# A change to a kernel

A Trainium2 kernel in Tile. Each change is traced through the code before it is run; then its result is given, and at the end why.

## The inputs

From the reference program:

~~~python
kernel_name = 'mk_macaron_d2_jaxref_r4_8c5c6d'
~~~

The reference program's inputs, by name, type and shape:

~~~text
L0_attn_x: float32 [8, 512, 256]
L0_attn_wq: float32 [256, 256]
L0_attn_wk: float32 [256, 256]
L0_attn_wv: float32 [256, 256]
L0_attn_in_proj_w: float32 [768, 256]
L0_attn_in_proj_b: float32 [768]
L0_attn_out_w: float32 [256, 256]
L0_attn_out_b: float32 [256]
L0_ffn_Wg: float32 [256, 8]
L0_ffn_W1: float32 [8, 256, 1024]
L0_ffn_b1: float32 [8, 1024]
L0_ffn_W2: float32 [8, 1024, 256]
L0_ffn_b2: float32 [8, 256]
L1_attn_w_q: float32 [16, 256, 64]
L1_attn_w_k: float32 [16, 256, 64]
L1_attn_w_v: float32 [16, 256, 64]
L1_attn_w_o: float32 [1024, 256]
L1_ffn_gate_w: float32 [16, 256]
L1_ffn_w1: float32 [16, 256, 128]
L1_ffn_w2: float32 [16, 128, 256]
L1_ffn_w3: float32 [16, 256, 128]
L1_ffn_ws1: float32 [256, 256]
L1_ffn_ws2: float32 [256, 256]
L1_ffn_ws3: float32 [256, 256]
~~~

## The kernel

This version passes the check below. Parts that the changes do not touch are left out, as marked.

~~~python
from contextlib import ExitStack
import numpy as np
import concourse.bass as bass
import concourse.tile as tile
from concourse import mybir
from concourse.masks import make_identity
F32 = mybir.dt.float32
BF16 = mybir.dt.bfloat16
I32 = mybir.dt.int32
AF = mybir.ActivationFunctionType
ALU = mybir.AluOpType
AX = mybir.AxisListType
# ... lines 13 to 19 left out
TT = NT // P
DC = D // P
QT = S // P
# ... lines 23 to 25 left out
ST = K0 // P
# ... lines 27 to 39 left out
class Kernel:
# ... lines 41 to 46 left out
        self.late = self.wide = None
# ... lines 48 to 73 left out
        self.same = const.tile([P, P], F32, name="same")
# ... lines 75 to 84 left out
        self.before = const.tile([P, P], F32, name="before")
# ... lines 86 to 90 left out
    def clear(self, zero, part, parts):
        a, b = SLOTS * part // parts, SLOTS * (part + 1) // parts
        for rows in (self.slots_d, self.ys_d):
            rows = rows.rearrange("(j p) d -> p j d", p=P)
            self.nc.sync.dma_start(out=rows[:, a:b, :], in_=bc(zero, 1, b - a))
# ... lines 96 to 124 left out
    def ln_apply(self, stats, g, xn, xnT, psum, tag, bufs):
        nc = self.nc
        mv, rstd = stats
        for i in range(QT):
            t = g * QT + i
            nc.vector.tensor_scalar(
                xn[:, i, :], self.x[:, t, :], mv[:, t, 0:1], rstd[:, t : t + 1],
                ALU.subtract, ALU.mult,
            )
        for c in range(DC):
            tp = psum.tile([P, CH], F32, name="tp", tag=tag, bufs=bufs)
            for i in range(QT):
                nc.tensor.transpose(tp[:, i * P : i * P + P], xn[:, i, c * P : c * P + P], self.ident)
            self.evict(xnT[:, c, :], tp, c)
    def evict(self, out, in_, n):
        if n % 2:
            self.nc.scalar.copy(out, in_)
        else:
            self.nc.vector.tensor_copy(out, in_)
    def ffn0(self, n, beside):
        with ExitStack() as ctx:
            E = mybir.EngineType
            with self.tc.manual_schedule(engines={E.PE, E.DVE, E.Activation, E.Pool}):
                self._ffn0(ctx, n, beside)
    def _ffn0(self, ctx, n, beside):
        nc, tc, w = self.nc, self.tc, self.w
        pool = ctx.enter_context(tc.tile_pool(name=f"f0_{n}", bufs=1))
        work = ctx.enter_context(tc.tile_pool(name=f"f0w_{n}", bufs=2))
        psum = ctx.enter_context(tc.tile_pool(name=f"f0p_{n}", bufs=2, space=PSUM))
# ... lines 154 to 159 left out
        J = TT // 2
# ... lines 161 to 170 left out
        lg = psum.tile([P, TT, E0], F32, name="lg", tag="rt", bufs=1)
        stats = mv, rstd = self.ln_tiles(pool)
        xns, xnTs = {}, {}
        def rows(g):
            xn = xns[g] = work.tile([P, QT, D], F32, name="xn", bufs=3)
            for i in range(QT):
                t = g * QT + i
                (nc.vector, nc.gpsimd)[i % 2].tensor_scalar(
                    xn[:, i, :], self.x[:, t, :], mv[:, t, 0:1], rstd[:, t : t + 1], ALU.subtract, ALU.mult
                )
            nc.sync.dma_start(out=xn_rows[:, g * QT : g * QT + QT, 0:D], in_=xn)
        def columns(g):
            xnT = xnTs[g] = work.tile([P, DC, CH], F32, name="xnT", bufs=2)
            for c in range(DC):
                tp = psum.tile([P, CH], F32, name="tp", tag="tp")
                for i in range(QT):
                    nc.tensor.transpose(tp[:, i * P : i * P + P], xns[g][:, i, c * P : c * P + P], self.ident)
                nc.scalar.copy(xnT[:, c, :], tp)
        def logits(g):
            for i in range(QT):
                for c in range(DC):
                    nc.tensor.matmul(
                        lg[:, g * QT + i, :], lhsT=xnTs[g][:, c, i * P : i * P + P], rhs=wg[:, c, :],
                        start=(c == 0), stop=(c == DC - 1),
                    )
# ... lines 196 to 205 left out
        for g in range(TT // QT):
            if g % 2 == 0 and g < 6:
                self.ln_range(pool, stats, (g // 2 + 1) * 8, 8)
            rows(g)
            columns(g)
            if g > 0:
                logits(g - 1)
        wts = weights(0)
        sigmoid(0, 24)
        logits(TT // QT - 1)
# ... lines 216 to 240 left out
            at = work.tile([P, 1], F32, name="at", bufs=4)
# ... lines 242 to 253 left out
                at = work.tile([P, 1], F32, name="at", bufs=4)
# ... lines 255 to 259 left out
        at = search(high, lower_bits)
# ... lines 261 to 263 left out
        at = search(vals, lambda: None)
# ... lines 265 to 273 left out
        more = psum.tile([P, 2], F32, name="more", tag="psI", bufs=1)
        total(more[:, 0:1], self.same, sums[:, 0:1])
        total(more[:, 1:2], self.before, sums[:, 1:2])
# ... lines 277 to 279 left out
        nc.vector.tensor_copy(lim, more[:, 1:2])
        nc.vector.tensor_scalar(lim, more[:, 0:1], lim[:, 0:1], -1.0, ALU.add, ALU.mult)
# ... lines 282 to 305 left out
        def indices(e):
# ... lines 307 to 311 left out
            two = work.tile([P, 2, J, 2 * ST], BF16, name="two")
            nc.vector.tensor_tensor(two[:, :, :, 0:ST], hot, bc(self.bands, 3, ST), ALU.mult)
            nc.vector.tensor_scalar(two[:, :, :, ST:], hot, self.lanes[:, 0:1], None, ALU.mult)
            ps = psum.tile([P, 2 * ST], F32, name="psI", tag="psI", bufs=1)
            for k in range(4):
# ... lines 317 to 321 left out
                for i in range(8):
                    nc.tensor.matmul(
                        ps, lhsT=hot_lo[:, i, :], rhs=two[:, c, j0 + i, :],
# ... lines 325 to 388 left out
        for e in range(E0):
# ... lines 390 to 393 left out
            if e == E0 // 2:
                beside()
# ... lines 396 to 405 left out
    def reload(self, groups):
        rows = self.acc_d.rearrange("(t p) d -> p t d", p=P)
        for g in groups:
            ts = slice(g * QT, g * QT + QT)
            self.nc.sync.dma_start(out=self.x[:, ts, :], in_=rows[:, ts, :])
    def attn0_weights(self, pool):
        nc, w = self.nc, self.w
        def load(name, cols):
            t = pool.tile([P, DC, cols], F32, name=f"{name}_sb")
            nc.sync.dma_start(out=t, in_=w[name].rearrange("(c p) o -> p c o", p=P))
            return t
        first = [load(x, D) for x in ("wqT", "wkT", "wvT")]
# ... lines 418 to 421 left out
        second = [load(x, D) for x in ("wqiT", "wkiT")]
# ... lines 423 to 428 left out
    def _attn0(self, ctx, weights):
        nc, tc, w = self.nc, self.tc, self.w
        pool = ctx.enter_context(tc.tile_pool(name="a0", bufs=1))
        work = ctx.enter_context(tc.tile_pool(name="a0w", bufs=2))
        psum = ctx.enter_context(tc.tile_pool(name="a0p", bufs=1, space=PSUM))
# ... lines 434 to 485 left out
        def based(b):
            rows = self.x[:, b * QT : b * QT + QT, :]
            nc.gpsimd.tensor_tensor(rows, rows, bc(bo, 1, QT), ALU.add)
        def normal(b):
            def run():
                mv, rstd = stats
                st = seq[b] = {}
                xn = st["xn"] = work.tile([P, QT, D], F32, name="xn", bufs=1)
                st["xnT"] = work.tile([P, DC, CH], F32, name="xnT")
                for i in range(QT):
                    t = b * QT + i
                    nc.vector.tensor_scalar(
                        xn[:, i, :], self.x[:, t, :], mv[:, t, 0:1], rstd[:, t : t + 1],
                        ALU.subtract, ALU.mult,
                    )
                if b > 1:
                    based(b)
            return run
        def turned(b, c):
            def run():
                st = seq[b]
                tp = bank("tp")
                for i in range(QT):
                    nc.tensor.transpose(
                        tp[:, i * P : i * P + P], st["xn"][:, i, c * P : c * P + P], self.ident
                    )
                nc.scalar.copy(st["xnT"][:, c, :], tp)
            return run
        def rope(b, n, c):
            def run():
# ... lines 516 to 523 left out
                nc.scalar.copy(raw, pp)
                engine = nc.vector if b == 0 and n == 0 else nc.gpsimd
                if engine is nc.vector:
# ... lines 527 to 539 left out
            return run
        def value(b, i):
            def run():
                st = seq[b]
                if i == 0:
                    st["v"] = work.tile([P, QT, H0, 32], F32, name="v")
                    nc.gpsimd.memset(st["v"][:, :, :, HD0:], 1.0)
                pp = bank("pv")[:, :D]
                for k in range(DC):
                    nc.tensor.matmul(
                        pp, lhsT=st["rope", 2][:, k, i * P : i * P + P], rhs=wvi[:, k, :],
                        start=(k == 0), stop=(k == DC - 1),
                    )
                nc.scalar.copy(st["v"][:, i, :, :HD0], pp.rearrange("p (h d) -> p h d", h=H0))
            return run
        def sides(b, m, a):
            def run():
                st = seq[b]
                pq = bank("pq")
                for k in range(DC):
                    nc.tensor.matmul(
                        pq, lhsT=second[a][:, k, m * P : m * P + P], rhs=st["rope", a][:, k, :],
                        start=(k == 0), stop=(k == DC - 1),
                    )
                t = work.tile([P, CH], F32, name=f"qk{a}", bufs=1)
                nc.scalar.activation(
                    t, pq, AF.Identity, bias=bqk[:, a, m : m + 1], scale=(1.0 / HD0**0.5, 1.0)[a]
                )
                for u in range(2):
                    n = NC * b + 2 * m + u
                    ch = chunk.setdefault(n, {})
                    to = ch[a] = wide[n % 6][a]
                    for h in range(4):
                        nc.sync.dma_start(
                            out=to[32 * h : 32 * h + HD0, :],
                            in_=t[(4 * u + h) * HD0 : (4 * u + h + 1) * HD0, :],
                        )
            return run
        def side(b, i):
            def run():
                o = seq[b]["o"]
                tp = psum.tile([P, DC, P], F32, name="tpo", tag="m", bufs=1)
                for c in range(DC):
                    nc.tensor.transpose(tp[:, c, :], o[:, i, c * P : c * P + P], self.ident)
                oT = seq[b]["oT", i] = work.tile([P, DC, P], F32, name="oT")
                nc.scalar.copy(oT, tp)
            return run
        def out(b, i):
            def run():
                t = b * QT + i
                yp = psum.tile([P, D], F32, name="yp", tag="m", bufs=1)
                for c in range(DC):
                    nc.tensor.matmul(
                        yp, lhsT=seq[b]["oT", i][:, c, :], rhs=wo[:, c, :], start=(c == 0), stop=(c == DC - 1)
                    )
                nc.vector.tensor_tensor(self.x[:, t, :], self.x[:, t, :], yp, ALU.add)
            return run
# ... lines 597 to 616 left out
        def lower(n):
            if n >= N:
                return None
            def run():
                tp = psum.tile([P, CH], F32, name="tpm", tag="m", bufs=1)
                for qt in range(QT):
                    nc.tensor.transpose(
                        tp[:, qt * P : qt * P + P], tops[n % 3][:, qt].rearrange("p h d -> p (h d)"), self.ident
                    )
                q = chunk[n][2] = work.tile([P, CH], F32, name="qm")
                nc.vector.tensor_tensor(q, chunk[n][0], tp, ALU.subtract)
            return run
# ... lines 629 to 644 left out
        def products(n, kt):
# ... lines 646 to 655 left out
            if kt == QT - 1:
                zs = ch["zs"] = work.tile([P, CH], F32, name="zs")
                nc.scalar.copy(zs, ch["z"])
        def divide(n):
            if n < 0:
                return None
            def run():
                b, c = divmod(n, NC)
                if c == 0:
                    seq[b]["o"] = work.tile([P, QT, D], F32, name="o")
                tp = psum.tile([P, CH], F32, name="tpz", tag="m", bufs=1)
                for qt in range(QT):
                    nc.tensor.transpose(
                        tp[:, qt * P : qt * P + P], chunk[n]["zs"][:, qt * P : qt * P + P], self.ident
                    )
                tz = work.tile([P, QT, 4, 32], F32, name="tz", bufs=1)
                nc.scalar.copy(tz.rearrange("p q h d -> p (q h d)"), tp)
                rec = work.tile([P, QT, 4], F32, name="rec", bufs=3)
                nc.vector.reciprocal(rec, tz[:, :, :, HD0])
                nc.gpsimd.tensor_tensor(
                    seq[b]["o"][:, :, 4 * c * HD0 : 4 * (c + 1) * HD0].rearrange("p q (h d) -> p q h d", h=4),
                    tz[:, :, :, :HD0], bc(rec, 3, HD0), ALU.mult,
                )
            return run
# ... lines 680 to 707 left out
        def do(*units):
            for unit in units:
                if unit is not None:
                    unit()
        E = mybir.EngineType
        with tc.manual_schedule(engines={E.PE, E.DVE, E.Activation}):
# ... lines 714 to 734 left out
            for g in range(G):
                n, kt = divmod(g, QT)
                b, half = divmod(g // 8, 2)
                if g % 8 == 0:
                    units = (first_half, second_half)[half](b)
# ... lines 740 to 747 left out
                one, two = units[g % 8]
# ... lines 749 to 751 left out
                do(one)
# ... lines 753 to 759 left out
                do(two)
# ... lines 761 to 764 left out
    def attn1_weights(self, got):
        w = self.w
        if got is None:
# ... lines 768 to 773 left out
    def attn1(self, weights, beside, after):
        with ExitStack() as ctx:
            self._attn1(ctx, weights, beside, after)
    def _attn1(self, ctx, weights, beside, after):
        nc, tc, w = self.nc, self.tc, self.w
        pool = ctx.enter_context(tc.tile_pool(name="a1", bufs=1, reuse_waits="tile"))
        work = ctx.enter_context(tc.tile_pool(name="a1w", bufs=2, reuse_waits="tile"))
        psum = ctx.enter_context(tc.tile_pool(name="a1p", bufs=1, space=PSUM, reuse_waits="tile"))
# ... lines 782 to 787 left out
        def prepare(b):
            st = seq[b] = {"z": []}
            def norm(c):
                def run():
                    mv, rstd = stats
                    if c == 0:
                        if b in (0, 3, 5):
                            self.ln_range(pool, stats, b * QT, {0: 3, 3: 2, 5: 3}[b] * QT)
                        st["xn"] = work.tile([P, QT, D], F32, name="xn", bufs=1)
                        st["xnT"] = work.tile([P, DC, CH], F32, name="xnT")
                        for i in range(QT):
                            t = b * QT + i
                            nc.vector.tensor_scalar(
                                st["xn"][:, i, :], self.x[:, t, :], mv[:, t, 0:1], rstd[:, t : t + 1],
                                ALU.subtract, ALU.mult,
                            )
                        rows = self.x[:, b * QT : b * QT + QT, :]
                        nc.gpsimd.tensor_tensor(rows, rows, st["xn"], ALU.add)
                    tp = psum.tile([P, CH], F32, name="tpn", tag="m", bufs=3)
                    for i in range(QT):
                        nc.tensor.transpose(
                            tp[:, i * P : i * P + P], st["xn"][:, i, c * P : c * P + P], self.ident
                        )
                    self.evict(st["xnT"][:, c, :], tp, c)
                return run
            def value(i, h):
                def run():
                    if i == 0:
                        st["v", h] = work.tile([P, QT, CH], F32, name="v", bufs=3)
                    pp = psum.tile([P, CH], F32, name="pv", tag="m", bufs=3)
                    for k in range(DC):
                        nc.tensor.matmul(
                            pp, lhsT=st["xnT"][:, k, i * P : i * P + P], rhs=wv[:, k, h * CH : h * CH + CH],
                            start=(k == 0), stop=(k == DC - 1),
                        )
                    nc.vector.tensor_copy(st["v", h][:, i, :], pp)
                return run
# ... lines 825 to 827 left out
        def heads(n):
            b, c = divmod(n, NC)
            ch = chunk[n] = {}
            def side(a):
                def run():
                    pp = psum.tile([P, CH], F32, name="pq", tag="m", bufs=3)
                    for k in range(DC):
                        nc.tensor.matmul(
                            pp, lhsT=(wq, wk)[a][:, k, c * P : c * P + P], rhs=seq[b]["xnT"][:, k, :],
                            start=(k == 0), stop=(k == DC - 1),
                        )
                    t = ch[a] = work.tile([P, CH], F32, name=f"qk{a}", bufs=3)
                    if a == 0:
                        nc.scalar.mul(t, pp, 1.0 / DK1**0.5)
                    else:
                        nc.vector.tensor_copy(t, pp)
                return run
# ... lines 845 to 879 left out
        def products(n):
            b, c = divmod(n, NC)
            ch = chunk[n]
            def run():
                zp = psum.tile([P, CH], F32, name="zp", tag="z", bufs=1)
                for k in range(QT):
                    for j in range(2):
                        h, at = divmod((2 * c + j) * DK1, CH)
                        nc.tensor.matmul(
                            zp[DK1 * j : DK1 * j + DK1, :], lhsT=seq[b]["v", h][:, k, at : at + DK1],
                            rhs=ch["eT"][:, j, k, :], start=(k == 0), stop=(k == QT - 1),
                        )
                rec = work.tile([P, QT, 2], F32, name="rec", bufs=3)
                nc.vector.reciprocal(rec, ch["sums"])
                wide = work.tile([P, QT, 2, DK1], F32, name="wide", bufs=1)
                nc.gpsimd.tensor_copy(wide, bc(rec, 3, DK1))
                ch["wide"], ch["zp"] = wide, zp
            def scale():
# ... lines 898 to 903 left out
                nc.scalar.copy(rs, rp)
# ... lines 905 to 907 left out
            return [run, scale]
        def project(b):
            def out(i):
                def run():
                    t = b * QT + i
                    yp = psum.tile([P, D], F32, name="yp", tag="m", bufs=3)
                    for c in range(NC):
                        nc.tensor.matmul(
                            yp, lhsT=seq[b]["z"][c][:, i * P : i * P + P], rhs=wo[:, c, :],
                            start=(c == 0), stop=(c == NC - 1),
                        )
                    nc.vector.tensor_tensor(self.x[:, t, :], self.x[:, t, :], yp, ALU.add)
                return run
# ... lines 921 to 926 left out
        steps = after.routing(0, front.lg, front.pool, row_psum, lambda: None)
        groups = after.parts[0] // QT
        def ahead(n):
            i = n - (NC * groups + 2)
            if i == 0:
                front.stats()
            elif 1 <= i <= groups:
                return front.units(i - 1, row_psum)
            elif groups < i:
                advance(steps, 6)
            return []
        with tc.manual_schedule(engines={mybir.EngineType.PE, mybir.EngineType.Pool}):
            for piece in prepare(0) + heads(0) + heads(1):
# ... lines 940 to 942 left out
            coming = prepare(1)
            for n in range(N):
                b, c = divmod(n, NC)
                if c == 0:
                    coming = prepare(b + 1) if b + 1 < B else []
# ... lines 948 to 953 left out
                for half in range(2):
# ... lines 955 to 959 left out
                    if half == 0 and n > 0:
                        for _ in range(min(TOPK, len(beside))):
                            beside.pop(0)(behind)
                    t = 2 * n + half - 2 * N + after.parts[0]
# ... lines 964 to 980 left out
    def topk(self, pool, vals, n, k, hots):
# ... lines 982 to 985 left out
        for r in range(k):
            m = pool.tile([P, T], F32, name="m", bufs=2)
            nc.vector.tensor_reduce(m, left, AX.X, ALU.max)
            yield
# ... lines 990 to 992 left out
            yield
# ... lines 994 to 996 left out
            yield
            if r < k - 1:
                nc.vector.scalar_tensor_tensor(left, hots[:, r], -2.0, left, ALU.mult, ALU.add)
class Grouped:
    def __init__(self, k, n, parts):
        self.k, self.n, self.parts = k, n, parts
        last = len(parts) - 1
        self.base = [sum(parts[:h]) for h in range(last + 2)]
# ... lines 1005 to 1008 left out
        self.closed = [0] + [sum(h <= g for h, _ in order) for g in range(last)]
# ... lines 1010 to 1015 left out
        self.groups = []
        for at, (h, j) in enumerate(order):
            g = self.groups[-1] if self.groups else None
            if g and g[0] == h and g[1] + g[2] == j and g[2] < 4 and at not in self.ready:
                g[2] += 1
            else:
                self.groups.append([h, j, 1])
        late = k.late
        self.slot = late.tile([P, TOPK, TT], I32, name="slot", bufs=2)
# ... lines 1025 to 1027 left out
        self.rest = late.tile([P, E1], F32, name="rest")
        self.ends = late.tile([P, 2], F32, name="ends")
        self.ended = late.tile([P, 2, len(parts)], F32, name=f"ended{len(parts)}")
        self.stats = k.ln_tiles(late)
        self.sent, self.of_part = [], [[] for _ in parts]
        self.got, self.y = [], {}
        self.stored = []
    def rows(self, engine, out, t):
        mv, rstd = self.stats
        engine.tensor_scalar(
            out, self.k.x[:, t, :], mv[:, t, 0:1], rstd[:, t : t + 1], ALU.subtract, ALU.mult
        )
    def send(self, h, t, row):
        nc, tc = self.k.nc, self.k.tc
        at = self.base[h] + t
        for r in range(TOPK):
# ... lines 1044 to 1048 left out
            before = self.sent[-4:-3]
# ... lines 1050 to 1052 left out
            tc.declare_no_dep(inst, group=f"read{self.n}", reason="rows of other tiles")
            tc.add_to_no_dep_group(f"slots{self.n}", inst)
            self.sent.append(inst)
            self.of_part[h].append(inst)
    def routing(self, h, lg, pool, row_psum, then):
        k, nc = self.k, self.k.nc
        HT = self.parts[h]
# ... lines 1060 to 1068 left out
        yield
# ... lines 1070 to 1074 left out
        yield from k.topk(pool, best, N_GROUPS, TOPK_GROUPS, gh)
        nc.vector.tensor_tensor(gh[:, 0], gh[:, 0], gh[:, 1], ALU.add)
        masked = pool.tile([P, HT, E1], F32, name="masked")
        nc.vector.tensor_tensor(
            masked.rearrange("p t (g j) -> p (t g) j", g=N_GROUPS), grouped,
            bc(gh[:, 0].rearrange("p t g -> p (t g)"), 2, GS), ALU.mult,
        )
        yield
        hots = pool.tile([P, TOPK, HT, E1], F32, name="hots")
        yield from k.topk(pool, masked, E1, TOPK, hots)
        chosen = pool.tile([P, E1, HT], F32, name="chosen")
        view = chosen.rearrange("p e t -> p t e")
        nc.vector.tensor_tensor(view, hots[:, 0], hots[:, 1], ALU.add)
        nc.vector.tensor_tensor(view, view, hots[:, 2], ALU.add)
        yield
        nc.vector.tensor_tensor(view, view, hots[:, 3], ALU.add)
        flat = "p e t -> p (e t)"
        carry = pool.tile([P, E1, HT], F32, name="masked")
        nc.vector.memset(carry, 1.0)
        nc.vector.memset(carry[:, :, 0:1], 0.0)
        yield
        yield
        pb = row_psum(E1 * HT)
        nc.tensor.matmul(pb, lhsT=k.ones, rhs=chosen.rearrange(flat), start=True, stop=True)
        at = pool.tile([P, E1, HT], F32, name=f"left{E1}")
        nc.vector.tensor_tensor_scan(at.rearrange(flat), carry.rearrange(flat), pb, 0.0, ALU.mult, ALU.add)
        count = pool.tile([P, E1], I32, name="count")
        nc.vector.tensor_copy(count, at[:, :, HT - 1])
        nc.vector.tensor_tensor(at.rearrange(flat), at.rearrange(flat), pb, ALU.subtract)
        pa = row_psum(E1 * HT)
        nc.tensor.matmul(pa, lhsT=k.tri, rhs=chosen.rearrange(flat), start=True, stop=True)
        def small(name, dtype=F32, cols=E1):
            return pool.tile([P, cols], dtype, name=name)
        over_i, over, tiles = small("over_i", I32), small("over"), small("tiles")
        nc.vector.tensor_scalar(over_i, count, P - 1, None, ALU.bitwise_and)
        nc.vector.tensor_scalar(count, count, 7, None, ALU.arith_shift_right)
        nc.vector.tensor_copy(tiles, count)
        nc.vector.tensor_copy(over, over_i)
        yield
        full = small("full")
        first = 0.0 if h == 0 else self.ends[:, 0:1]
        nc.vector.tensor_tensor_scan(full, k.ones[:, 0:E1], tiles, first, ALU.mult, ALU.add)
        begin, limit, jump = small("begin"), small("limit"), small("jump")
        nc.vector.tensor_tensor(begin, full, tiles, ALU.subtract)
        nc.vector.tensor_scalar(begin, begin, float(P), None, ALU.mult)
        nc.vector.tensor_scalar(limit, tiles, float(P), None, ALU.mult)
        if h == 0:
            nc.vector.scalar_tensor_tensor(jump, k.iota[:, 0:E1], -1.0, full, ALU.mult, ALU.subtract)
            nc.vector.tensor_scalar(jump, jump, float(SLOTS - 1), float(P), ALU.add, ALU.mult)
        else:
            nc.vector.scalar_tensor_tensor(jump, self.rest, 1.0, full, ALU.add, ALU.subtract)
            nc.vector.scalar_tensor_tensor(jump, jump, float(P), self.free, ALU.mult, ALU.subtract)
        nc.vector.tensor_tensor(at.rearrange(flat), at.rearrange(flat), pa, ALU.add)
        yield
        jumps = [(limit, jump)]
        if h > 0:
            limit, jump, more, other = small("limit2"), small("jump2"), small("more"), small("other")
            nc.vector.tensor_tensor(limit, jumps[0][0], self.free, ALU.add)
            nc.vector.tensor_tensor(more, over, self.free, ALU.is_ge)
            nc.vector.tensor_tensor_scan(other, k.ones[:, 0:E1], more, self.ends[:, 1:2], ALU.mult, ALU.add)
            nc.vector.scalar_tensor_tensor(jump, other, -1.0, self.rest, ALU.mult, ALU.subtract)
            nc.vector.tensor_scalar(jump, jump, float(SLOTS - 1), float(P), ALU.add, ALU.mult)
            jumps.append((limit, jump))
            yield
        beyond = [pool.tile([P, E1, HT], F32, name=x) for x in ("masked", "score2")[: len(jumps)]]
        for b, (limit, jump) in zip(beyond, jumps):
            nc.vector.tensor_tensor(b, at, bc(limit, 2, HT), ALU.is_ge)
            nc.vector.tensor_tensor(b, b, bc(jump, 2, HT), ALU.mult)
        yield
        nc.vector.tensor_tensor(at, at, bc(begin, 2, HT), ALU.add)
        for b in beyond:
            nc.vector.tensor_tensor(at, at, b, ALU.add)
        yield
        ts = slice(self.base[h], self.base[h + 1])
        where = pool.tile([P, TOPK, HT], F32, name="where")
        for r in range(0, TOPK, 2):
            pick = pool.tile([P, 2, HT, E1], F32, name="pick")
            nc.vector.tensor_tensor(
                pick, hots[:, r : r + 2], bc(at.rearrange("p e t -> p t e"), 1, 2), ALU.mult
            )
            nc.vector.tensor_reduce(where[:, r : r + 2], pick, AX.X, ALU.add)
        nc.vector.tensor_copy(self.slot[:, :, ts], where)
        then()
        yield
        past = small("past")
        nc.vector.tensor_scalar(
            past, full, k.lanes[:, 0:1], None, ALU.is_le, ALU.add, accum_out=self.ended[:, 0, h : h + 1]
        )
        last = h == len(self.parts) - 1
# ... lines 1164 to 1169 left out
        elif last or len(self.parts) > 1:
# ... lines 1171 to 1174 left out
        yield
        yield
        yield
        row = row_psum(P)
        nc.tensor.matmul(row[0:1, :], lhsT=number, rhs=k.ident, start=True, stop=True)
        tiles = slice(self.closed[h], P if last else self.closed[h + 1])
# ... lines 1181 to 1183 left out
        yield
        if not last:
# ... lines 1186 to 1190 left out
            else:
                nc.vector.tensor_copy(self.ends[:, 1:2], other[:, E1 - 1 :])
                nc.vector.tensor_scalar(jump, jump, 1.0 / P, 1.0, ALU.mult, ALU.add)
                nc.vector.tensor_tensor(jump, jump, more, ALU.mult)
                nc.vector.tensor_tensor(self.rest, self.rest, jump, ALU.add)
                nc.vector.scalar_tensor_tensor(self.free, more, float(P), self.free, ALU.mult, ALU.add)
                nc.vector.tensor_tensor(self.free, self.free, over, ALU.subtract)
            yield
        nc.vector.tensor_tensor(hots, hots, bc(score, 1, TOPK), ALU.mult)
        yield
# ... lines 1201 to 1203 left out
    def gather(self, t, r):
# ... lines 1205 to 1216 left out
        for store, tiles in self.stored:
# ... lines 1218 to 1220 left out
        tc.declare_no_dep(inst, group=f"stored{self.n}", keep=keep, reason="rows of other tiles")
        tc.add_to_no_dep_group(f"got{self.n}", inst)
        self.got.append(inst)
    def add(self, t, r, behind=None):
# ... lines 1225 to 1228 left out
        if behind is not None:
            self.k.tc.add_manual_dep(inst, behind.name, ORDER, reason="its rows may be late")
    def collect(self, then=None):
        def step(t, r):
            def run(behind=None):
                if t >= 2:
                    self.add(t - 2, r, behind)
                    if then is not None and r == TOPK - 1:
                        then(t - 2)
                if t < TT:
                    self.gather(t, r)
            return run
        return [step(t, r) for t in range(TT + 2) for r in range(TOPK)]
    def enter(self, ctx):
# ... lines 1243 to 1245 left out
        self.work = ctx.enter_context(tc.tile_pool(name=f"f1w_{n}", bufs=2, reuse_waits="tile"))
        self.route = ctx.enter_context(tc.tile_pool(name=f"f1r_{n}", bufs=1, reuse_waits="tile"))
        self.psum = ctx.enter_context(tc.tile_pool(name=f"f1p_{n}", bufs=1, space=PSUM, reuse_waits="tile"))
        self.xn = k.wide.tile([P, TT, D], F32, name="wide")
        self.xnT, self.acts, self.lg = {}, {}, {}
# ... lines 1251 to 1271 left out
                out=self.w13[:, es, :, INTER:], in_=w["w3"][es].rearrange("e (c p) i -> p e c i", p=P)
            )
            nc.sync.dma_start(out=self.w2[:, es], in_=w["w2"][es].rearrange("e p d -> p e d"))
    def normal(self, g):
        for t in range(g * QT, g * QT + QT):
            self.rows(self.k.nc.vector, self.xn[:, t, :], t)
    def columns(self, g):
        nc = self.k.nc
        self.xnT[g] = self.pool.tile([P, DC, CH], F32, name="xnT", bufs=5)
        for c in range(DC):
            tp = self.psum.tile([P, CH], F32, name="tp", tag="x", bufs=2)
            for i in range(QT):
                nc.tensor.transpose(
                    tp[:, i * P : i * P + P], self.xn[:, g * QT + i, c * P : c * P + P], self.k.ident
                )
            nc.scalar.copy(self.xnT[g][:, c, :], tp)
    def logits(self, g):
        lg = self.row_psum(QT * E1).rearrange("p (t e) -> p t e", e=E1)
        for i in range(QT):
            for c in range(DC):
                self.k.nc.tensor.matmul(
                    lg[:, i, :], lhsT=self.xnT[g][:, c, i * P : i * P + P], rhs=self.gw[:, c, :],
                    start=(c == 0), stop=(c == DC - 1),
                )
        h = sum(g * QT >= b for b in self.base[1:-1])
        if h not in self.lg:
            self.lg[h] = self.route.tile([P, self.parts[h], E1], F32, name="lg", bufs=2)
        at = g * QT - self.base[h]
        self.k.nc.vector.tensor_copy(self.lg[h][:, at : at + QT, :], lg)
    def prepare(self, h):
        k = self.k
        a, b = self.base[h], self.base[h + 1]
        for t in range(a, b, 2):
            k.ln_moments(self.route, self.stats, t, 2)
# ... lines 1306 to 1320 stand in the diff
                self.send(h, t, self.xn[:, self.base[h] + t, :])
        return self.routing(h, self.lg[h], self.route, self.row_psum, send)
    def row_psum(self, cols):
        t = self.psum.tile([P, CH], F32, name="pp", tag="lg", bufs=1)
        return t[:, :cols]
    def shared(self, g):
        nc, x = self.k.nc, self.k.x
        SC = SHARED // P
        def hidden(s):
            hs = []
            def pe():
                for wt in (self.ws1, self.ws3):
                    hp = self.psum.tile([P, CH], F32, name="hp", tag="h", bufs=2)
                    for c in range(DC):
                        nc.tensor.matmul(
                            hp, lhsT=wt[:, c, s * P : s * P + P], rhs=self.xnT[g][:, c, :],
                            start=(c == 0), stop=(c == DC - 1),
                        )
                    hs.append(hp)
                sg = self.work.tile([P, CH], F32, name="sg")
                nc.scalar.activation(sg, hs[0], AF.Silu)
                hs.append(sg)
            def dve():
                at = self.acts[g, s] = self.work.tile([P, CH], F32, name="at", bufs=4)
                nc.vector.tensor_tensor(at, hs[2], hs[1], ALU.mult)
            return pe, dve
        def outputs(i):
            box = []
            t = g * QT + i
            def pe():
                yp = self.psum.tile([P, D], F32, name="yp", tag="y", bufs=2)
                box.append(yp)
                for c in range(SC):
                    nc.tensor.matmul(
                        yp, lhsT=self.acts[g, c][:, i * P : i * P + P], rhs=self.ws2[:, c, :],
# ... lines 1356 to 1361 left out
    def tile_steps(self):
        k, nc, tc = self.k, self.k.nc, self.k.tc
        psum, work = self.psum, self.work
        LOAD = 4
        where = [(g, i, a + i) for g, (h, a, n) in enumerate(self.groups) for i in range(n)]
        st = [{} for _ in where]
        xs, ys = {}, {}
        def load(g):
            if g >= len(self.groups) or g in xs:
                return
            h, a, n = self.groups[g]
            assert all(len(self.of_part[i]) == TOPK * self.parts[i] for i in range(h + 1))
            xs[g] = work.tile([P, LOAD, D], F32, name="xs", bufs=3)
            inst = nc.sync.dma_start(
                out=xs[g][:, :n, :], in_=k.slots_d.rearrange("(j p) d -> p j d", p=P)[:, a : a + n, :]
            ).ins
            sent = [i for part in self.of_part[: h + 1] for i in part]
            for other in sent:
                tc.add_manual_dep(inst, other.name, SYNC, reason="all rows of the part are there")
            if h < len(self.parts) - 1:
                tc.declare_no_dep(inst, group=f"slots{self.n}", keep=sent, reason="rows of other tiles")
                tc.add_to_no_dep_group(f"read{self.n}", inst)
        def turn(j):
            g, i, number = where[j]
            h = self.groups[g][0]
# ... lines 1387 to 1390 left out
            nc.scalar.copy(st[j]["xT"], tp)
            if number < FULL:
                e = nc.tensor.value_load(self.owner[0:1, number : number + 1], min_val=0, max_val=E1 - 1)
            else:
                e = SLOTS - 1 - number
            st[j]["e"] = bass.ds(e, 1) if number < FULL else slice(e, e + 1)
            if i == 0:
                load(g + 1)
                if g + 2 < len(self.groups) and self.groups[g + 2][0] == h:
                    load(g + 2)
        def hide(j):
            hp = psum.tile([P, 2, P], F32, name="hs", tag="h", bufs=2)
            for c in range(DC):
                nc.tensor.matmul(
                    hp.rearrange("p a i -> p (a i)"), lhsT=st[j]["xT"][:, c, :],
                    rhs=self.w13[:, st[j]["e"], c, :].rearrange("p e i -> p (e i)"),
                    start=(c == 0), stop=(c == DC - 1),
                )
            sg = work.tile([P, P], F32, name="sgs", bufs=3)
            nc.scalar.activation(sg, hp[:, 0, :], AF.Silu)
            st[j]["a"] = work.tile([P, P], F32, name="as", bufs=4)
            nc.vector.tensor_tensor(st[j]["a"], sg, hp[:, 1, :], ALU.mult)
        def back(j):
            tp = psum.tile([P, P], F32, name="tpa", tag="a", bufs=1)
            nc.tensor.transpose(tp, st[j]["a"], k.ident)
            st[j]["aT"] = work.tile([P, P], F32, name="aT", bufs=3)
            nc.scalar.copy(st[j]["aT"], tp)
        def give(j):
            g, i, number = where[j]
            h, a, n = self.groups[g]
            yp = psum.tile([P, D], F32, name="yps", tag="y", bufs=2)
            nc.tensor.matmul(
                yp, lhsT=st[j]["aT"],
                rhs=self.w2[:, st[j]["e"], :].rearrange("p e d -> p (e d)"), start=True, stop=True,
# ... lines 1425 to 1431 stand in the diff
                ).ins
                tc.declare_no_dep(inst, group=f"got{self.n}", reason="rows of other tiles")
                tc.add_to_no_dep_group(f"stored{self.n}", inst)
                self.stored.append((inst, n))
        def step(i):
            for stage, lag in ((turn, 0), (hide, 1), (back, 3), (give, 4)):
                if 0 <= i - lag < len(where):
                    stage(i - lag)
        return load, step, len(where) + 4
def advance(steps, n):
    for _ in range(n):
        if next(steps, "end") == "end":
            return False
    return True
class Pump:
    def __init__(self):
# ... lines 1448 to 1453 stand in the diff
                pe, dve = self.units.pop(0)
# ... lines 1455 to 1462 stand in the diff
    nc = k.nc
    with ExitStack() as ctx, k.tc.manual_schedule(engines={E.PE, E.DVE, E.Activation, E.Pool, E.SP}):
        k.reload(range(2))
        f.enter(ctx)
        f.shared_weights()
        k.reload(range(2, TT // QT))
        f.expert_weights()
        pump = Pump()
# ... lines 1471 to 1516 stand in the diff
            step(i)
            if i >= begin and i % 8 == 0 and (weights is None or len(weights) < 4):
                weights = k.attn1_weights(weights)
            if i >= begin and len(coming) > (TT + 2 - f.base[2]) * TOPK:
                coming.pop(0)()
        return weights, coming
class Front:
    def __init__(self, k, f, ctx):
        self.k, self.f = k, f
        self.pool = ctx.enter_context(k.tc.tile_pool(name="front", bufs=1, reuse_waits="tile"))
        self.gw = self.pool.tile([P, DC, E1], F32, name="gw")
        k.nc.sync.dma_start(out=self.gw, in_=k.w["gate_wT"].rearrange("(c p) e -> p c e", p=P))
        self.lg = self.pool.tile([P, f.parts[0], E1], F32, name="chosen")
        self.xn = {}
    def stats(self):
        self.k.ln_range(self.pool, self.f.stats, 0, self.f.parts[0])
    def normal(self, t, n):
        if t % QT == 0:
            self.xn = self.pool.tile([P, QT, D], F32, name="xn")
        for i in range(t % QT, t % QT + n):
            self.f.rows(self.k.nc.gpsimd, self.xn[:, i, :], t - t % QT + i)
        return self.xn
    def units(self, g, row_psum):
        k, nc = self.k, self.k.nc
        xn = self.normal(g * QT, QT)
        xnT = self.pool.tile([P, DC, CH], F32, name="xnT")
        def column(c):
            def run():
                tp = row_psum(CH)
                for i in range(QT):
                    nc.tensor.transpose(tp[:, i * P : i * P + P], xn[:, i, c * P : c * P + P], k.ident)
                k.evict(xnT[:, c, :], tp, c)
            return run
        def logits():
            lg = row_psum(QT * E1).rearrange("p (t e) -> p t e", e=E1)
            for i in range(QT):
                for c in range(DC):
                    nc.tensor.matmul(
                        lg[:, i, :], lhsT=xnT[:, c, i * P : i * P + P], rhs=self.gw[:, c, :],
                        start=(c == 0), stop=(c == DC - 1),
                    )
            nc.vector.tensor_copy(self.lg[:, g * QT : g * QT + QT, :], lg)
        return [column(c) for c in range(DC)] + [logits]
    def send(self, t):
        self.f.send(0, t, self.normal(t, 1)[:, t % QT, :])
def ffn1_after(k, f, out):
# ... lines 1563 to 1565 left out
    with ExitStack() as ctx, k.tc.manual_schedule(engines={E.PE, E.DVE, E.Activation, E.Pool, E.SP}):
        f.enter(ctx)
        a = f.parts[0]
        load, step, total = f.tile_steps()
        f.expert_weights()
        load(0)
        f.shared_weights()
        part = f.prepare(1)
        while advance(part, 1):
            pass
        part = f.route_and_send(1)
# ... lines 1577 to 1583 left out
        rest, more = list(range(a // QT)), True
        for i in range(total):
            step(i)
            more = more and advance(part, 2)
            if not more and rest and i % 4 == 0:
# ... lines 1589 to 1592 left out
        pump = Pump()
        order = list(range(a // QT, TT // QT)) + list(range(a // QT))
        def hidden(g):
            def turned():
                if g not in f.xnT:
                    f.columns(g)
# ... lines 1599 to 1603 left out
        groups = [hidden(g) for g in order]
        pump.feed(groups[0][0])
        for one, two in zip(groups, groups[1:]):
            pump.feed(two[0] + one[1])
        pump.feed(groups[-1][1])
        at = 0
        while pump.units or pump.pending:
            pump.run(1)
# ... lines 1612 to 1614 left out
        for late in coming:
            late()
def tile_kernel(tc, w, out):
    with ExitStack() as ctx:
# ... lines 1619 to 1626 left out
        k.late = ctx.enter_context(tc.tile_pool(name="late", bufs=1))
        k.wide = ctx.enter_context(tc.tile_pool(name="wide", bufs=1))
        one = Grouped(k, 0, (8, 8, 8, 8))
        weights, coming = ffn1_before(k, one)
        two = Grouped(k, 1, (20, 12))
        k.attn1(weights, coming, two)
        ffn1_after(k, two, out)
# ... lines 1634 to 1692 left out
~~~

## The check

Each version is built for the chip and then run in the instruction-level simulator with its race detector on. The run must end, and the outputs must be finite and agree with the reference within bounds. A version can fail by a data race, a semaphore race, a deadlock, NaN or inf, wrong values, a read of memory that it has not written, or a refusal by the build. The simulator fills memory that was never written with NaN and refuses most reads of bytes that still belong to an earlier tile. Tile gives a tile its slot at its first write; tiles of one tag take their slots in the order in which the code first writes them, while other ready work may be reordered; a deadlock over slots is found when the kernel is built.

## Change 1, to the kernel above

~~~diff
--- before.py
+++ after.py
@@ -1306,15 +1306,14 @@
             yield
         k.ln_finish(self.route, self.stats, a, b - a)
         yield
-        for g in range(a // QT, b // QT):
-            for t in range(g * QT, g * QT + QT, 2):
-                for i in range(t, t + 2):
-                    self.rows(k.nc.vector, self.xn[:, i, :], i)
+        for t in range(a, b, 2):
+            for i in range(t, t + 2):
+                self.rows(k.nc.vector, self.xn[:, i, :], i)
+            yield
+        for work in (self.columns, self.logits):
+            for g in range(a // QT, b // QT):
+                work(g)
                 yield
-            self.columns(g)
-            yield
-            self.logits(g)
-            yield
     def route_and_send(self, h):
         def send():
             for t in range(self.parts[h]):
@@ -1425,7 +1424,10 @@
             )
             if i == 0:
                 ys["at"] = work.tile([P, LOAD, D], F32, name="ys", bufs=2)
-            nc.vector.tensor_copy(ys["at"][:, i, :], yp)
+            if j < self.closed[-1] and len(self.parts) > 2:
+                nc.scalar.copy(ys["at"][:, i, :], yp)
+            else:
+                nc.vector.tensor_copy(ys["at"][:, i, :], yp)
             if i == n - 1:
                 inst = nc.sync.dma_start(
                     out=k.ys_d.rearrange("(j p) d -> p j d", p=P)[:, a : a + n, :], in_=ys["at"][:, :n, :]
@@ -1448,6 +1450,10 @@
         self.units, self.pending = [], None
     def feed(self, more):
         self.units += more
+    def flush(self):
+        if self.pending is not None:
+            self.pending()
+            self.pending = None
     def run(self, n):
         for _ in range(n):
             if self.units:
@@ -1455,8 +1461,7 @@
                 pe()
             else:
                 dve = None
-            if self.pending is not None:
-                self.pending()
+            self.flush()
             self.pending = dve
 def ffn1_before(k, f):
     E = mybir.EngineType
@@ -1471,46 +1476,39 @@
         groups = [f.shared(g) for g in range(TT // QT)]
         load, step, total = f.tile_steps()
         at = 0
-        def units(*which):
-            for g in which:
-                pump.feed(groups[g][0])
-                if g > 0:
-                    pump.feed(groups[g - 1][1])
-        def beside(routing, preparing):
-            more = advance(routing, 2)
-            return advance(preparing, 1) or more
         one = f.prepare(0)
         while advance(one, 1):
             pass
-        routing, preparing = f.route_and_send(0), f.prepare(1)
-        units(0, 1)
-        while beside(routing, preparing):
+        for h in range(2):
+            pair = groups[2 * h : 2 * h + 2]
+            pump.feed(pair[0][0] + pair[1][0] + pair[0][1] + pair[1][1])
+            routing, preparing, more = f.route_and_send(h), f.prepare(h + 1), True
+            while more:
+                sent = bool(f.of_part[h])
+                more = advance(routing, 3)
+                if sent:
+                    more = advance(preparing, 2) or more
+                pump.run(1)
+        pump.flush()
+        load(0)
+        for h in (2, 3):
+            one, two = groups[2 * h], groups[2 * h + 1]
+            pump.feed(one[0] + two[0] + one[1] + two[1])
+            routing, preparing, more = f.route_and_send(h), f.prepare(3) if h == 2 else iter(()), True
+            while at < f.closed[h - 1] or more:
+                if at < f.closed[h - 1]:
+                    step(at)
+                    at += 1
+                if at % 4 == 0 or at == f.closed[h - 1]:
+                    pump.run(1)
+                more = advance(routing, 2)
+                more = advance(preparing, 1) or more
+                pump.flush()
+        while pump.units or pump.pending:
             pump.run(1)
-        load(0)
-        routing, preparing = f.route_and_send(1), f.prepare(2)
-        units(2, 3)
-        while beside(routing, preparing):
-            pump.run(1)
-        routing, preparing = f.route_and_send(2), f.prepare(3)
-        for h in (2, 3):
-            more = True
-            while at < f.closed[h - 1]:
-                step(at)
-                at += 1
-                more = beside(routing, preparing)
-            units(h + 2)
-            while more:
-                more = beside(routing, preparing)
-                pump.run(1)
-            if h == 2:
-                routing, preparing = f.route_and_send(3), iter(())
         while at < f.closed[3]:
             step(at)
             at += 1
-        units(6, 7)
-        pump.feed(groups[7][1])
-        while pump.units or pump.pending:
-            pump.run(1)
         coming = f.collect()
         begin, weights = f.ready[0] + 6, None
         for i in range(at, total):
~~~

### Trace

1. Hunks in order.
 a. `prepare`: all `rows` first, then `self.columns` for each group, then `self.logits` for each. Touches `xn`, `xnT` (bufs=5), PSUM tags "x" (2) and "lg" (1), and the `lg` tile (bufs=2).
 b. `give`: for `j < self.closed[-1]` with more than two parts, the PSUM to `ys` copy moves to ScalarE. Touches tag "y" (2) and `ys` (2).
 c. `Pump.flush` is new, and `run` calls it.
 d. `ffn1_before`: a new order of routing, preparing, shared units and tile steps. `load(0)` now follows `route_and_send(1)`. Touches tags "h", "y", "x", "lg", and `xnT`, `at`, `xs`, `owner`.

2. `prepare`. For `one`, parts are (8, 8, 8, 8), so part 0 has a=0, b=8: rows at t=0,2,4,6, then columns(0), columns(1), logits(0), logits(1). For `two`, `prepare(1)` has a=20, b=32: columns 5,6,7 then logits 5,6,7. Does columns-before-logits need too many `xnT` slots? At most 3 are newly live there, against 5. `tp` is freed by the scalar copy written right after its transposes. `logits` takes `row_psum`, which its own `tensor_copy` frees before the next call. Local `work` hides nothing, since the methods use `self.work`. `self.xn` rows are written before columns reads them. Closed.

3. Does `self.lg[h]` exist when `route_and_send(h)` evaluates it eagerly? lg[0] comes from the fully run `one`. lg[1] is made by `prepare(1)` in trip h=0, lg[2] by `prepare(2)` in trip h=1, lg[3] by `prepare(3)` in trip h=2. That requires each loop to exhaust preparing. In the first loop preparing moves only when `sent` is true. `then()` fills `of_part[h]` and is followed by a yield, three more, one after `row`, one under `if not last` and one after the `hots` multiply. With `advance(routing, 3)` the trip that sends cannot finish routing, so the next trip sees `sent` true. After that `more = advance(preparing, 2) or more` is false only when both have ended. The second loop combines both unconditionally; an ended generator keeps returning False. Both loops drain.

4. `lg` has bufs=2: lg[2] takes lg[0]'s slot in trip h=1, after routing(0) is wholly written. lg[3] takes lg[1]'s in trip h=2, after routing(1). No later reader remains.

5. `xnT` with bufs=5 is the likeliest slot deadlock, because engine order is fixed. xnT[0..3] exist after trip h=0. xnT[5] needs xnT[0] free, xnT[6] needs xnT[1], xnT[7] needs xnT[2]. Readers are logits and the hidden units. Counting visible yields for routing(0): 1+6+1+12+1+2 before the counts, then 4 up to `then`, about 7 after it; 34 in all. That is about 12 trips, and preparing starts near trip 10 with 13 yields at 2 per trip. So about 16 pump runs per trip of h. A pair has 2*SC+8 units. `at` has bufs=4 and the old feed kept two groups' acts live, so SC is at most 2 and a pair is at most 12 units. The hidden ones are the first 4. Hidden(0) and hidden(1) are written in trip h=0, hidden(2) and hidden(3) early in trip h=1, before columns(7) in trip h=2. Live at the end: at most 4,5,6,7, four of the five slots. The count fits.

6. `at` order: the feed is `one[0] + two[0] + one[1] + two[1]`. Four hidden units write acts (g,0),(g,1),(g+1,0),(g+1,1): four slots. The next pair's first `at` comes after all eight outputs. Does the first output unit read an act not yet created? When its `pe()` runs, only the last dve of `two` is pending; all acts of `one` exist. That dve then runs in `flush` before further outputs of `two`. Holds.

7. Pending dve against slots. In trips h=0,1: pe(n+1) asks for two "h" banks, the second waits for dve(n), and dve(n) is the next DVE instruction written. DVE does not wait on pe(n+1) before it. Routing's pb matmul and its scan come after both. In trips h=2,3: `step`, perhaps `run(1)`, routing, preparing, `flush`. So no shared unit is pending when `hide` asks for tag "h" or `give` for tag "y". Between `run` and `flush`, routing and preparing use only tags "lg" and "x". With `pump.flush()` before `load(0)`, nothing of h=1 is pending. No ring of waits is formed.

8. Loads and the assert. `load(0)` runs after parts 0 and 1 are sent. For h=2, steps stay below closed[1]; the last group there loads a part 1 group, already sent. For h=3, steps below closed[2] reach at most a part 2 group, sent in trip h=2. The closing loop below closed[3] reaches part 3, sent in trip h=3. A `load` of a part before the last declares `keep=sent`, and every `load` adds manual SYNC dependencies on every send of its part and of the parts before it, so its DRAM reads are ordered although `slots` writes of others are exempt. Moving `load(0)` later only puts part 1's sends earlier in the text; they are in the exempt group. No race on kept bytes.

9. `owner`: turn reads column `number` in a tile of part h-2 while routing(h) runs. Routing(h-2) ended in an earlier trip, and it writes `slice(self.closed[h], ...)` for its own part. Available before `value_load`.

10. `x` hazards: outputs(g) add into x after preparation. Pair (0,1) follows prepare(0), (2,3) follows prepare(1), (4,5) follows prepare(2), (6,7) follows prepare(3). Would LN see a changed x? Each group's statistics and rows are written before its units are fed, so values stay.

11. Leftover units: if few trips have `at % 4 == 0`, groups 4,5 units carry into h=3; the feed appends. `while pump.units or pump.pending` drains everything before collect. All eight groups are added once.

12. `give` on ScalarE: PSUM fp32 into SBUF fp32 is a legal read and write for that engine, and the Trainium skill's PSUM page lets ScalarE read PSUM. The ACT copy waits for the PE matmul just written, and `ys` slot reuse waits for a store two groups earlier, issued earlier on SP. `closed[-1]` is closed[3] here; for two parts the condition is false. A group split between engines would still write disjoint `i` columns, and the store depends on both. Tag "y" is shared with outputs, whose DVE reads are flushed. Tile orders the same-bank accesses of two engines within one tile.

13. Names: `beside` and `units` as local functions are gone, and no printed later line uses them; `at`, `load`, `step` survive. No new tile, so no space sum. Lines 96-124 hold the `route` scratch of LN, undecided on the page, though preparing was interleaved with routing before as well.

14. Weighing: nothing found breaks. The riskiest new access is the columns(7) write into a reused `xnT` slot, closed by the h=1 feed of `pair[0][0]` first with a `pump.run(1)` each trip. The forecast is that the version passes; what risk is left lies in unseen scratch tags and slot order.

Verdict before the run: it passes the check (chance of passing: 87 in 100).

### Result

The version deadlocked.

~~~text
DeadlockException: Deadlock detected!
Tile rest_18561 (needed by I-26079, InstTensorScalarPtr from kernel.py::1189) is waiting for a slot of tag 'rest' (without tag= or offset=, a tile's tag is its name) of pool 'late' (bufs=1); all of that tag's slots are held by rest_12538.
Tile ends_18562 (needed by I-26080, InstMemset from kernel.py::1190) is waiting for a slot of tag 'ends' (without tag= or offset=, a tile's tag is its name) of pool 'late' (bufs=1); all of that tag's slots are held by ends_12539.
Tile pp_13985 (needed by I-13986, InstMatmult from kernel.py::1292) is waiting for a slot of tag 'lg' of pool 'f1p_0' (bufs=1); all of that tag's slots are held by pp_13976.
If the tiles on a line above must be live at the same time, raise bufs= for their tag or give some of them another tag.
  line 1688, in kernel: nc = program(arrays, tile_kernel)
  line 1682, in program: with tile.TileContext(nc) as tc:
~~~

## Trying a fix

The last `pp` line is the core: `pp_13985`, wanted by the `logits` matmul (I-13986, line 1292), waits on `pp_13976`, the only "lg" slot. Nine numbers apart fits `pa` in `routing`: tile, matmul, three `small` tiles, four DVE instructions, then a `yield`. Its reader, the add into `at`, follows that yield. By the printed yields it is number 24, so at two per trip `routing` of part 2 stops there in trip 12. The new `prepare` order makes step 12 `logits(6)`; formerly it was `columns`. PE waits for the add, which stands on DVE behind the copy out of `logits`. The `rest` and `ends` lines are later tiles queued behind this. A repair must write `pa`'s reader before the yield; that cures every interleaving, whereas shifting trips only moves it.

~~~diff
--- before.py
+++ after.py
@@ -1104,4 +1104,5 @@
         pa = row_psum(E1 * HT)
         nc.tensor.matmul(pa, lhsT=k.tri, rhs=chosen.rearrange(flat), start=True, stop=True)
+        nc.vector.tensor_tensor(at.rearrange(flat), at.rearrange(flat), pa, ALU.add)
         def small(name, dtype=F32, cols=E1):
             return pool.tile([P, cols], dtype, name=name)
@@ -1125,5 +1126,4 @@
             nc.vector.scalar_tensor_tensor(jump, self.rest, 1.0, full, ALU.add, ALU.subtract)
             nc.vector.scalar_tensor_tensor(jump, jump, float(P), self.free, ALU.mult, ALU.subtract)
-        nc.vector.tensor_tensor(at.rearrange(flat), at.rearrange(flat), pa, ALU.add)
         yield
         jumps = [(limit, jump)]
~~~

With the add written next to its matmul, `pa` is released before any other generator can ask for "lg", so `logits(6)` waits only on work already queued. Nothing printed between the old and new place reads or writes `at`, and `count` is taken earlier, so values stay. No tile or yield is added. The remaining risk is a second fault hidden by this one, in the new trip order, the `xnT` slots or the ScalarE copies; the counts favour a pass. Chance of passing: 84 in 100.

The patched version passed the check.

The passing run confirms that `pa`'s late reader was the fault and that nothing else stops the build or spoils the values; the patched version was not run on a chip. The patch cures the fault for the check and keeps every part of change 1. It gives up no work: the scan into `full` and the work on `begin`, `limit` and `jump` now follow the add. The try wrote that a repair "must" move the reader and that shifting trips "only moves" the fault; that is too strong, since the kernel before the change passed with the late add, because no `logits` segment fell in the gap. A trip order that keeps `logits` out of it would also build, but would depend on the counts. No hunk was tested alone.

## Why change 1 failed

The deciding rule is that a bank of a one-slot tag may not be held across a yield when the other generator can write an instruction that waits for that tag's next tile ahead of the holder's last reader on an engine whose order `manual_schedule` fixes. The slot count is `bufs=1` in `row_psum`. The kernel before the change had the same late add, but its segment 12 was the second `self.columns(g)`, on tag "x"; its logits fell at 9 and 13.

On a chip. The build stops while the instructions are being ordered, so no program exists and nothing reaches a chip.

The trace in hindsight. Step 7 failed: it wrote that "routing and preparing use only tags "lg" and "x"" and closed with "No ring of waits is formed." It named the shared tag, then assumed that sharing was harmless, and searched only for rings through `Pump`. Step 2 had closed `lg` on the point that `logits` frees its own bank, without asking whether `routing` holds that bank across a yield. The lines that form the ring were printed. The count of 24 assumes that the left-out lines of `routing` and `topk` hold no yield and that `TOPK_GROUPS` is 2 and `TOPK` is 4, as the uses of `gh` and `hots` suggest; the gap of nine numbers in the message agrees with it.

Step 5 even counted 23 yields before this segment and 13 in `prepare`, but used them only for `xnT` slots and never lined them up at 2 and 1 per trip. The patched version shows that its other slot counts raised no further fault in the check.

To carry over. When a change reorders the segments of one generator interleaved with another, or the rate at which they advance, list each tile that is held across a yield and whose tag may have no free slot left, and count which segment of the other generator lands there. If it takes the same tag while no slot is free and puts an instruction that waits for the new tile ahead of the holder's last reader on a fixed-order engine, the build deadlocks.
